# A change to a kernel

A Trainium2 kernel in raw Bass. Each change is traced through the code before it is run; then its result is given, and at the end why.

## The inputs

From the reference program:

~~~python
kernel_name = 'mk_cond_resid_d2_seqx_r4_1578d0'
~~~

The reference program's inputs, by name, type and shape:

~~~text
x: float32 [8, 256, 1024]
condB_coeff: float32 [8]
itok_B_0_23: int32 [8]
mask_Bx4096x4096_ik1: int32 [8, 1024, 1024]
L0_cond_W: float32 [1024, 1024]
L0_cond_b: float32 [1024]
L1_cond_W: float32 [1024, 1024]
L1_cond_b: float32 [1024]
L1_cond_lora_As: float32 [32, 1024, 16]
L1_cond_lora_Bs: float32 [32, 16, 1024]
~~~

## The kernel

This version passes the check below.

~~~python
from contextlib import ExitStack
import concourse.bass as bass
from concourse import mybir
ALU = mybir.AluOpType
ACT = mybir.ActivationFunctionType
F32 = mybir.dt.float32
F32R = mybir.dt.float32r
I32 = mybir.dt.int32
P = 128
BANK = 512
RING = 4
SCALING = 2.0
def cond_residual_two_layers(nc, x, coeff, slot_ids, mask, w0, b0, w1, b1, lora_a, lora_b, out):
    NB, T, D = x.shape
    SLOTS, _, R = lora_a.shape
    KT = D // P
    ST = T // P
    NH = D // BANK
    PAIR = BANK // T
    XG = KT // PAIR
    OG = ST * NH
    WCH = 4
    WG = 2 * KT
    W0C = D // WCH
    LR = 3 * 2 * R
    KS = LR + 2
    assert PAIR == 2 and ST == 2 and NH == 2 and XG == 4 and OG == 4 and LR == 96
    with ExitStack() as ctx:
        def sb(name, shape, dt):
            return ctx.enter_context(nc.sbuf_tensor(name, shape, dt))
        def sem(name):
            return ctx.enter_context(nc.semaphore(name))
        ident = sb("ident", [P, P], F32)
        coeff_all = sb("coeff_all", [P, NB], F32)
        coeff_pairs = sb("coeff_pairs", [P, NB, 2], F32)
        coeff_now = sb("coeff_now", [P, 2], F32)
        ids = sb("ids", [1, NB], I32)
        b0_rows = sb("b0_rows", [KT, P], F32)
        b0_cols = sb("b0_cols", [P, KT], F32)
        w_stage = sb("w_stage", [P, 2, D * W0C // P], F32)
        w0_t = sb("w0_t", [P, KT, D], F32)
        w1_hi = sb("w1_hi", [P, KT, D], F32R)
        w1_lo = sb("w1_lo", [P, KT, D], F32R)
        masks = sb("masks", [P, RING, D], I32)
        sums = masks[:].bitcast(F32)
        wc_hi = sb("wc_hi", [P, RING, D], F32R)
        wc_lo = sb("wc_lo", [P, RING, D], F32R)
        x_rows = sb("x_rows", [P, ST, D], F32)
        x_hi = sb("x_hi", [P, KT, T], F32R)
        x_lo = sb("x_lo", [P, KT, T], F32R)
        y_hi = sb("y_hi", [P, KT, T], F32R)
        y_lo = sb("y_lo", [P, KT, T], F32R)
        a_raw = sb("a_raw", [P, KT, R], F32)
        a_parts = sb("a_parts", [P, KT, 3, 2 * R], F32R)
        b_raw = sb("b_raw", [P, D], F32)
        b_stack = sb("b_stack", [P, D], F32R)
        h_stack = sb("h_stack", [P, T], F32R)
        z_rows = sb("z_rows", [P, OG, BANK], F32)
        y_ps = [ctx.enter_context(nc.psum_tensor(f"y_ps{j}", [P, BANK], F32)) for j in range(XG)]
        z_ps = [ctx.enter_context(nc.psum_tensor(f"z_ps{j}", [P, BANK], F32)) for j in range(2)]
        t_ps = [ctx.enter_context(nc.psum_tensor(f"t_ps{j}", [P, BANK], F32)) for j in range(2)]
        consts_in = sem("consts_in")
        ids_in = sem("ids_in")
        b1_in = sem("b1_in")
        x_half_in = [sem(f"x_half_in{j}") for j in range(2)]
        x_in = sem("x_in")
        w_in = [sem(f"w_in{j}") for j in range(3)]
        mask_in = [sem(f"mask_in{j}") for j in range(RING)]
        lora_in = sem("lora_in")
        z_out = [sem(f"z_out{g}") for g in range(OG)]
        ident_zero = sem("ident_zero")
        ident_done = sem("ident_done")
        pairs_done = sem("pairs_done")
        b1_done = sem("b1_done")
        ones_done = sem("ones_done")
        diag_done = sem("diag_done")
        lora_hi_done = sem("lora_hi_done")
        lora_lo_done = sem("lora_lo_done")
        b0_ps = sem("b0_ps")
        b0_done = sem("b0_done")
        wt_ps = sem("wt_ps")
        w0_left = sem("w0_left")
        w0_right = sem("w0_right")
        w1_hi_done = sem("w1_hi_done")
        w1_lo_done = sem("w1_lo_done")
        xt_ps = sem("xt_ps")
        x_hi_done = sem("x_hi_done")
        x_lo_done = sem("x_lo_done")
        coeff_set = sem("coeff_set")
        signed_done = sem("signed_done")
        sum_done = sem("sum_done")
        wc_hi_done = sem("wc_hi_done")
        wc_lo_done = sem("wc_lo_done")
        block_used = sem("block_used")
        y_full = sem("y_full")
        y_hi_done = sem("y_hi_done")
        y_lo_done = sem("y_lo_done")
        h_full = sem("h_full")
        h_hi_done = sem("h_hi_done")
        h_lo_done = sem("h_lo_done")
        z_full = sem("z_full")
        z_done = sem("z_done")
        x_v = x.rearrange("b (s p) d -> b p s d", p=P)
        mask_v = mask.rearrange("b (k p) o -> b k p o", p=P)
        out_v = out.rearrange("b (s p) (h n) -> b s h p n", p=P, n=BANK)
        w0_v = w0.rearrange("(a p) (q c) -> q p a c", p=P, c=W0C)
        w1_v = w1.rearrange("(h a p) (q c) -> h q p a c", p=P, h=NH, c=BANK)
        la_v = lora_a.rearrange("s (k p) r -> s p k r", p=P)
        stages = [w_stage[:, 0], w_stage[:, 1], z_rows[:].rearrange("p g n -> p (g n)")]
        w_chunks = [stages[j % 3].rearrange("p (a c) -> p a c", c=W0C if j < WCH else BANK) for j in range(2 * WCH)]
        t_bank = (0, 1, 1, 0)
        def need(eng, s, n):
            if not (isinstance(n, int) and n <= 0):
                eng.wait_ge(s, n)
        def weight_bank(j):
            if j < WG:
                return z_ps[j % 2]
            return (z_ps + t_ps)[j % 4] if j < WG + KT else y_ps[j % 4]
        def block_read(eng, b, k):
            if k < 0:
                b, k = b - 1, k + KT
            if isinstance(b, int) and b < 0:
                return
            if k == KT - 1:
                eng.wait_ge(y_full, XG * b + XG)
            else:
                eng.wait_ge(block_used, (KT - 1) * b + k + 1)
        block = ctx.enter_context(nc.Block())
        @block.sync
        def _(sp):
            def load_x(b):
                need(sp, xt_ps, XG * b)
                sp.dma_start(x_rows[:], x_v[bass.ds(b, 1)].rearrange("a p s d -> (a p) s d")).then_inc(x_in, 16)
            def load_mask(b, k):
                need(sp, wc_lo_done, KT * b + k - RING + 1)
                sp.dma_start(masks[:, k % RING, :],
                             mask_v[bass.ds(b, 1), k].rearrange("a p o -> (a p) o")).then_inc(mask_in[k % RING], 16)
            def load_weight(j):
                need(sp, wt_ps, 4 * (j - 2))
                src = w0_v[j] if j < WCH else w1_v[(j - WCH) // 2, (j - WCH) % 2]
                sp.dma_start(w_chunks[j], src).then_inc(w_in[j % 3], 16)
            def load_lora(b):
                slot = sp.value_load(ids[0:1, bass.ds(b, 1)], min_val=0, max_val=SLOTS - 1)
                need(sp, lora_lo_done, 4 * b)
                sp.dma_start(a_raw[:], la_v[bass.ds(slot, 1)].rearrange("a p k r -> (a p) k r")).then_inc(lora_in, 16)
                for j in range(6):
                    sp.dma_start(b_raw[j * R:(j + 1) * R, :],
                                 lora_b[bass.ds(slot, 1)].rearrange("a r o -> (a r) o")).then_inc(lora_in, 16)
            for h in range(2):
                sp.dma_start(x_rows[:, :, h * D // 2:(h + 1) * D // 2],
                             x_v[0][:, :, h * D // 2:(h + 1) * D // 2]).then_inc(x_half_in[h], 16)
            load_weight(0)
            load_mask(0, 0)
            load_weight(1)
            for k in range(1, RING):
                load_mask(0, k)
            load_weight(2)
            load_weight(3)
            load_mask(0, 4)
            load_mask(0, 5)
            load_weight(4)
            load_mask(0, 6)
            load_mask(0, 7)
            load_weight(5)
            load_mask(1, 0)
            sp.wait_ge(ids_in, 16)
            load_lora(0)
            load_x(1)
            load_weight(6)
            load_mask(1, 1)
            load_weight(7)
            for k in range(2, KT):
                load_mask(1, k)
            with sp.Fori(1, NB - 1) as b:
                load_lora(b)
                load_x(b + 1)
                for k in range(KT):
                    load_mask(b + 1, k)
            load_lora(NB - 1)
        @block.gpsimd
        def _(pool):
            pool.memset(ident[:], 0.0).then_inc(ident_zero, 1)
            pool.wait_ge(ident_zero, 1)
            pool.affine_select(out=ident[:], in_=ident[:], compare_op=ALU.not_equal, fill=1.0, base=0,
                               pattern=[[-1, P]], channel_multiplier=1).then_inc(ident_done, 1)
            pool.wait_ge(consts_in, 32)
            pool.tensor_scalar(coeff_pairs[:, :, 0], coeff_all[:], 2.0, None, ALU.mult).then_inc(pairs_done, 1)
            pool.tensor_scalar(coeff_pairs[:, :, 1], coeff_all[:], -1.0, None, ALU.mult).then_inc(pairs_done, 1)
            pool.wait_ge(ident_done, 1)
            def raise_diagonal(j):
                pool.wait_ge(w_in[j % 3], 16 * (j // 3 + 1))
                if j < WCH:
                    per = W0C // P
                    blocks = [w_chunks[j][:, j * per + n, n * P:(n + 1) * P] for n in range(per)]
                else:
                    h, q = divmod(j - WCH, 2)
                    blocks = [w_chunks[j][:, n, n * P:(n + 1) * P] for n in range(BANK // P)] if h == q else []
                for blk in blocks:
                    pool.tensor_tensor(blk, blk, ident[:], ALU.add).then_inc(diag_done, 1)
            for j in range(WCH):
                raise_diagonal(j)
            pool.wait_ge(diag_done, 8)
            pool.wait_ge(b1_in, 32)
            pool.tensor_copy(b_stack[LR:KS, :], b_raw[LR:KS, :]).then_inc(b1_done, 1)
            pool.wait_ge(b1_done, 1)
            pool.tensor_tensor(b_stack[LR:KS, :], b_raw[LR:KS, :], b_stack[LR:KS, :].bitcast(F32),
                               ALU.subtract).then_inc(b1_done, 1)
            pool.wait_ge(b1_done, 2)
            pool.tensor_copy(b_stack[LR:LR + 1, :], b_raw[LR:LR + 1, :]).then_inc(b1_done, 1)
            pool.wait_ge(b1_done, 3)
            for j in range(WCH, 2 * WCH):
                raise_diagonal(j)
            def lora_low(b):
                pool.wait_ge(lora_hi_done, 4 * (b + 1))
                for n in range(3):
                    pool.tensor_tensor(a_parts[:, :, n, R:2 * R], a_raw[:],
                                       a_parts[:, :, n, 0:R].bitcast(F32), ALU.subtract).then_inc(lora_lo_done, 1)
                pool.wait_ge(lora_lo_done, 4 * b + 3)
                pool.tensor_tensor(b_stack[4 * R:LR, :], b_raw[4 * R:LR, :],
                                   b_stack[4 * R:LR, :].bitcast(F32), ALU.subtract).then_inc(lora_lo_done, 1)
            with pool.Fori(0, NB) as b:
                lora_low(b)
        @block.tensor
        def _(pe):
            def weight_group(j):
                c, g = divmod(j, 4)
                if g == 0:
                    pe.wait_ge(w_in[c % 3], 16 * (c // 3 + 1))
                    pe.wait_ge(diag_done, (2, 4, 6, 8, 12, 12, 12, 16)[c])
                bank = weight_bank(j)
                if j < WG + 2:
                    need(pe, (w0_left, w0_right)[j % 2], j // 2)
                elif j < WG + 4:
                    pe.wait_ge(x_lo_done, XG)
                elif WG + KT <= j < WG + KT + 4:
                    pe.wait_ge(y_lo_done, PAIR * (j - WG - KT + 1))
                else:
                    pe.wait_ge(w1_lo_done, j - WG - 3)
                for n in range(4):
                    blk = (w_chunks[c][:, (g % 2) * 4 + n, (g // 2) * P:(g // 2 + 1) * P] if c < WCH
                           else w_chunks[c][:, n, g * P:(g + 1) * P])
                    ins = pe.transpose(bank[:, n * P:(n + 1) * P], blk, ident[:])
                ins.then_inc(wt_ps, 1)
            def x_group(b, g):
                if isinstance(b, int) and b == 0:
                    pe.wait_ge(x_half_in[g // 2], 16)
                elif g == 0:
                    pe.wait_ge(x_in, 16 * b)
                if isinstance(b, int) and b == 1 and g < 2:
                    pe.wait_ge(w1_lo_done, 7 + g)
                if g == 2:
                    pe.wait_ge(x_lo_done, XG * b + 2)
                if g == 3:
                    pe.wait_ge(x_lo_done, XG * b + 1)
                    need(pe, h_lo_done, b)
                bank = t_ps[t_bank[g]]
                for n in range(PAIR):
                    for s in range(ST):
                        ins = pe.transpose(bank[:, n * T + s * P:n * T + (s + 1) * P],
                                           x_rows[:, s, (PAIR * g + n) * P:(PAIR * g + n + 1) * P], ident[:])
                ins.then_inc(xt_ps, 1)
            def layer0_block(b, k):
                if k == 0:
                    pe.wait_ge(x_lo_done, XG * (b + 1))
                    need(pe, y_lo_done, KT * b)
                pe.wait_ge(wc_lo_done, KT * b + k + 1)
                for o in range(KT):
                    acc = y_ps[o // PAIR][:, (o % PAIR) * T:(o % PAIR + 1) * T]
                    for n, (w, xs) in enumerate(((wc_hi, x_hi), (wc_hi, x_lo), (wc_lo, x_hi))):
                        ins = pe.matmul(acc, w[:, k % RING, o * P:(o + 1) * P], xs[:, k, :],
                                        start=(k == 0 and o % PAIR == 0 and n == 0),
                                        stop=(k == KT - 1 and n == 2), skip_group_check=True)
                    if k == KT - 1 and o % PAIR == PAIR - 1:
                        ins.then_inc(y_full, 1)
                if k < KT - 1:
                    ins.then_inc(block_used, 1)
            def layer1_group(b, g, ks=range(KT), first=False):
                s, h = g % ST, g // ST
                if g == 0 and first:
                    pe.wait_ge(w1_lo_done, WG // 2)
                if g == 2 and first:
                    pe.wait_ge(w1_lo_done, WG)
                if ks[0] == 0:
                    need(pe, z_done, OG * b + g - 1)
                for k in ks:
                    if g == 0:
                        pe.wait_ge(y_lo_done, KT * b + k + 1)
                    for n, (ys, w) in enumerate(((y_hi, w1_hi), (y_hi, w1_lo), (y_lo, w1_hi))):
                        pe.matmul(z_ps[g % 2][:], ys[:, k, s * P:(s + 1) * P], w[:, k, h * BANK:(h + 1) * BANK],
                                  start=(k == 0 and n == 0), stop=False)
            def lora_hidden(b, first, last):
                if first:
                    pe.wait_ge(ones_done, 1)
                    pe.wait_ge(b1_done, 3)
                pe.wait_ge(lora_lo_done, 4 * (b + 1))
                if not last:
                    pe.wait_ge(x_lo_done, XG * (b + 1) + 1)
                for k in range(KT):
                    for n, ys in enumerate((y_hi, y_lo)):
                        ins = pe.matmul(t_ps[0][0:LR, 0:T], a_parts[:, k].rearrange("p n r -> p (n r)"), ys[:, k, :],
                                        start=(k == 0 and n == 0), stop=(k == KT - 1 and n == 1))
                ins.then_inc(h_full, 1)
            def close_group(b, g):
                s, h = g % ST, g // ST
                if g == 0:
                    pe.wait_ge(h_lo_done, b + 1)
                    pe.wait_ge(h_hi_done, b + 1)
                pe.matmul(z_ps[g % 2][:], h_stack[0:KS, s * P:(s + 1) * P], b_stack[0:KS, h * BANK:(h + 1) * BANK],
                          start=False, stop=True).then_inc(z_full, 1)
            def batch(b, first=False, last=False):
                for k in range(KT):
                    layer0_block(b, k)
                    if first:
                        for j in (range(2 * k + 6, 2 * k + 8) if k < 5 else range(4 * k - 4, 4 * k) if k < 7 else ()):
                            weight_group(j)
                if not last:
                    x_group(b + 1, 0)
                    x_group(b + 1, 1)
                layer1_group(b, 0, first=first)
                if first:
                    for j in range(24, 28):
                        weight_group(j)
                lora_hidden(b, first, last)
                layer1_group(b, 1, range(KT // 2))
                close_group(b, 0)
                if first:
                    for j in range(28, 32):
                        weight_group(j)
                layer1_group(b, 1, range(KT // 2, KT))
                close_group(b, 1)
                if not last:
                    x_group(b + 1, 2)
                    x_group(b + 1, 3)
                for g in (2, 3):
                    layer1_group(b, g, first=first)
                    close_group(b, g)
            pe.wait_ge(ident_done, 1)
            for g in range(XG):
                x_group(0, g)
            for j in range(4):
                weight_group(j)
            pe.wait_ge(consts_in, 32)
            pe.transpose(y_ps[0][:, 0:KT], b0_rows[:], ident[0:KT, 0:KT]).then_inc(b0_ps, 1)
            weight_group(4)
            weight_group(5)
            pe.wait_ge(b0_done, 1)
            batch(0, first=True)
            with pe.Fori(1, NB - 1) as b:
                batch(b)
            batch(NB - 1, last=True)
        @block.scalar
        def _(act):
            def set_coeff(b):
                need(act, signed_done, KT * b)
                act.activation(coeff_now[:], coeff_pairs[:, bass.ds(b, 1), :].rearrange("p a n -> p (a n)"),
                               ACT.Copy).then_inc(coeff_set, 1)
                act.wait_ge(coeff_set, b + 1)
            def signed_mask(b, k):
                act.wait_ge(mask_in[k % RING], 16 * (2 * b + k // RING + 1))
                act.activation(sums[:, k % RING, :], masks[:, k % RING, :], ACT.Identity,
                               bias=coeff_now[:, 1:2], scale=coeff_now[:, 0:1]).then_inc(signed_done, 1)
            def weights_high(b, k):
                act.wait_ge(sum_done, KT * b + k + 1)
                block_read(act, b, k - RING)
                act.activation(wc_hi[:, k % RING, :], sums[:, k % RING, :], ACT.Copy).then_inc(wc_hi_done, 1)
            def step(b, k, more=True):
                if k < KT - 1:
                    signed_mask(b, k + 1)
                elif more:
                    set_coeff(b + 1)
                    signed_mask(b + 1, 0)
                weights_high(b, k)
            def x_high(b, g):
                act.wait_ge(xt_ps, XG * b + g + 1)
                act.activation(x_hi[:, PAIR * g:PAIR * (g + 1), :], t_ps[t_bank[g]][:].rearrange(
                    "p (n t) -> p n t", n=PAIR), ACT.Copy).then_inc(x_hi_done, 1)
            def w0_left_copy(k):
                act.wait_ge(wt_ps, 2 * k + 1)
                act.activation(w0_t[:, k, 0:BANK], weight_bank(2 * k)[:], ACT.Copy).then_inc(w0_left, 1)
            def w1_high(j):
                act.wait_ge(wt_ps, j + 1)
                h, k = divmod(j - WG, KT)
                act.activation(w1_hi[:, k, h * BANK:(h + 1) * BANK], weight_bank(j)[:],
                               ACT.Copy).then_inc(w1_hi_done, 1)
            def y_high(b, g):
                act.wait_ge(y_full, XG * b + g + 1)
                for o in range(PAIR * g, PAIR * (g + 1)):
                    act.activation(y_hi[:, o, :], y_ps[g][:, (o % PAIR) * T:(o % PAIR + 1) * T], ACT.Identity,
                                   bias=b0_cols[:, o:o + 1]).then_inc(y_hi_done, 1)
            def h_high(b):
                act.wait_ge(h_full, b + 1)
                act.activation(h_stack[0:LR, :], t_ps[0][0:LR, 0:T], ACT.Copy, scale=SCALING).then_inc(h_hi_done, 1)
            def z_copy(b, g):
                act.wait_ge(z_full, OG * b + g + 1)
                need(act, z_out[g], 16 * b)
                act.activation(z_rows[:, g, :], z_ps[g % 2][:], ACT.Copy).then_inc(z_done, 1)
            def store(b, g):
                s, h = g % ST, g // ST
                act.wait_ge(z_done, OG * b + g + 1)
                act.dma_start(out_v[bass.ds(b, 1), s, h].rearrange("a p n -> (a p) n"),
                              z_rows[:, g, :]).then_inc(z_out[g], 16)
            def lora_high(b):
                act.wait_ge(lora_in, 16 * 7 * (b + 1))
                need(act, z_full, OG * b)
                for n in range(3):
                    act.activation(a_parts[:, :, n, 0:R], a_raw[:], ACT.Copy).then_inc(lora_hi_done, 1)
                act.activation(b_stack[0:LR, :], b_raw[0:LR, :], ACT.Copy).then_inc(lora_hi_done, 1)
            def batch(b, first=False, last=False):
                for k in range(0 if first else RING, KT):
                    step(b, k, not last and not first)
                    if first and k < KT - 2:
                        w0_left_copy(k + 2)
                    if first and k >= KT - 2:
                        for j in range(4 * k - 8, 4 * k - 4):
                            w1_high(j)
                    if k == RING + 1 and not first:
                        lora_high(b)
                for g in range(XG):
                    y_high(b, g)
                if not last:
                    x_high(b + 1, 0)
                    x_high(b + 1, 1)
                if first:
                    lora_high(b)
                    set_coeff(b + 1)
                    signed_mask(b + 1, 0)
                if not last:
                    step(b + 1, 0)
                    step(b + 1, 1)
                if first:
                    for j in range(24, 28):
                        w1_high(j)
                h_high(b)
                if first:
                    for j in range(28, 32):
                        w1_high(j)
                if not last:
                    step(b + 1, 2)
                z_copy(b, 0)
                store(b, 0)
                z_copy(b, 1)
                if not last:
                    x_high(b + 1, 2)
                    x_high(b + 1, 3)
                store(b, 1)
                if not last:
                    step(b + 1, 3)
                for g in (2, 3):
                    z_copy(b, g)
                    store(b, g)
            act.dma_start(coeff_all[:], coeff.rearrange("(a n) -> a n", a=1).to_broadcast([P, NB])).then_inc(consts_in, 16)
            act.dma_start(b0_rows[:], b0.rearrange("(k p) -> k p", p=P)).then_inc(consts_in, 16)
            act.dma_start(ids[:], slot_ids.rearrange("(a n) -> a n", a=1)).then_inc(ids_in, 16)
            for j in range(2):
                act.dma_start(b_raw[LR + j:LR + j + 1, :], b1.rearrange("(a n) -> a n", a=1)).then_inc(b1_in, 16)
            x_high(0, 0)
            x_high(0, 1)
            act.wait_ge(pairs_done, 2)
            set_coeff(0)
            x_high(0, 2)
            x_high(0, 3)
            signed_mask(0, 0)
            w0_left_copy(0)
            w0_left_copy(1)
            act.wait_ge(b0_ps, 1)
            act.activation(b0_cols[:], y_ps[0][:, 0:KT], ACT.Copy).then_inc(b0_done, 1)
            act.wait_ge(b0_done, 1)
            batch(0, first=True)
            with act.Fori(1, NB - 1) as b:
                batch(b)
            batch(NB - 1, last=True)
            for g in range(OG):
                act.wait_ge(z_out[g], 16 * NB)
        @block.vector
        def _(dve):
            def weights_sum(b, k):
                dve.wait_ge(signed_done, KT * b + k + 1)
                if isinstance(b, int) and b == 0:
                    dve.wait_ge(w0_left, k + 1)
                    dve.wait_ge(w0_right, k + 1)
                dve.tensor_tensor(sums[:, k % RING, :], sums[:, k % RING, :], w0_t[:, k, :],
                                  ALU.add).then_inc(sum_done, 1)
            def weights_low(b, k):
                dve.wait_ge(wc_hi_done, KT * b + k + 1)
                dve.wait_ge(sum_done, KT * b + k + 1)
                dve.tensor_tensor(wc_lo[:, k % RING, :], sums[:, k % RING, :],
                                  wc_hi[:, k % RING, :].bitcast(F32), ALU.subtract).then_inc(wc_lo_done, 1)
            def step(b, k, more=True):
                if k < KT - 1:
                    weights_sum(b, k + 1)
                elif more:
                    weights_sum(b + 1, 0)
                weights_low(b, k)
            def w0_right_copy(k):
                dve.wait_ge(wt_ps, 2 * k + 2)
                dve.tensor_copy(w0_t[:, k, BANK:D], weight_bank(2 * k + 1)[:]).then_inc(w0_right, 1)
            def x_low(b, g):
                dve.wait_ge(x_hi_done, XG * b + g + 1)
                dve.tensor_tensor(x_lo[:, PAIR * g:PAIR * (g + 1), :],
                                  t_ps[t_bank[g]][:].rearrange("p (n t) -> p n t", n=PAIR),
                                  x_hi[:, PAIR * g:PAIR * (g + 1), :].bitcast(F32),
                                  ALU.subtract).then_inc(x_lo_done, 1)
            def w1_low(j):
                dve.wait_ge(w1_hi_done, j - WG + 1)
                h, k = divmod(j - WG, KT)
                dve.tensor_tensor(w1_lo[:, k, h * BANK:(h + 1) * BANK], weight_bank(j)[:],
                                  w1_hi[:, k, h * BANK:(h + 1) * BANK].bitcast(F32),
                                  ALU.subtract).then_inc(w1_lo_done, 1)
            def y_low(b, g):
                dve.wait_ge(y_hi_done, KT * b + PAIR * (g + 1))
                for o in range(PAIR * g, PAIR * (g + 1)):
                    dve.scalar_tensor_tensor(out=y_lo[:, o, :], in0=y_ps[g][:, (o % PAIR) * T:(o % PAIR + 1) * T],
                                             scalar=b0_cols[:, o:o + 1], in1=y_hi[:, o, :].bitcast(F32),
                                             op0=ALU.add, op1=ALU.subtract).then_inc(y_lo_done, 1)
            def h_low(b):
                dve.wait_ge(h_hi_done, b + 1)
                dve.scalar_tensor_tensor(out=h_stack[2 * R:4 * R, :], in0=t_ps[0][2 * R:4 * R, 0:T], scalar=SCALING,
                                         in1=h_stack[2 * R:4 * R, :].bitcast(F32),
                                         op0=ALU.mult, op1=ALU.subtract).then_inc(h_lo_done, 1)
            def batch(b, first=False, last=False):
                for k in range(0 if first else RING, KT):
                    step(b, k, not last and not first)
                    if first and k < KT - 2:
                        w0_right_copy(k + 2)
                    if first and k >= KT - 2:
                        for j in range(4 * k - 8, 4 * k - 4):
                            w1_low(j)
                for g in range(XG):
                    y_low(b, g)
                if not last:
                    x_low(b + 1, 0)
                    x_low(b + 1, 1)
                    if first:
                        weights_sum(b + 1, 0)
                    step(b + 1, 0)
                    step(b + 1, 1)
                if first:
                    for j in range(24, 28):
                        w1_low(j)
                h_low(b)
                if first:
                    for j in range(28, 32):
                        w1_low(j)
                if not last:
                    step(b + 1, 2)
                    x_low(b + 1, 2)
                    x_low(b + 1, 3)
                    step(b + 1, 3)
            dve.memset(h_stack[LR:P, :].bitcast(F32), 1.0).then_inc(ones_done, 1)
            for g in range(XG):
                x_low(0, g)
            w0_right_copy(0)
            weights_sum(0, 0)
            w0_right_copy(1)
            dve.wait_ge(b0_done, 1)
            batch(0, first=True)
            with dve.Fori(1, NB - 1) as b:
                batch(b)
            batch(NB - 1, last=True)
def kernel(x, condB_coeff, itok_B_0_23, mask_Bx4096x4096_ik1, L0_cond_W, L0_cond_b, L1_cond_W, L1_cond_b,
           L1_cond_lora_As, L1_cond_lora_Bs):
    import numpy as np
    import concourse.bacc as bacc
    from concourse.bass_utils import run_bass_kernel_spmd
    nc = bacc.Bacc("TRN2", target_bir_lowering=False, num_devices=1, dynamic_dma_scratch_size=1024)
    given = {"x": x, "coeff": condB_coeff, "slot_ids": itok_B_0_23, "mask": mask_Bx4096x4096_ik1,
             "w0": L0_cond_W, "b0": L0_cond_b, "w1": L1_cond_W, "b1": L1_cond_b,
             "lora_a": L1_cond_lora_As, "lora_b": L1_cond_lora_Bs}
    arrays, args = {}, []
    for name, a in given.items():
        a = np.ascontiguousarray(a)
        arrays[f"in_{name}"] = a
        args.append(nc.dram_tensor(f"in_{name}", a.shape, mybir.dt.from_np(a.dtype), kind="ExternalInput").ap())
    args.append(nc.dram_tensor("out", arrays["in_x"].shape, F32, kind="ExternalOutput").ap())
    cond_residual_two_layers(nc, *args)
    result = run_bass_kernel_spmd(nc, [arrays], core_ids=[0])
    return result.results[0]["out"]
~~~

## The check

Each version is built for the chip and then run in the instruction-level simulator with its race detector on. The run must end, and the outputs must be finite and agree with the reference within bounds. A version can fail by a data race, a semaphore race, a deadlock, NaN or inf, wrong values, a read of memory that it has not written, or a refusal by the build. The simulator fills memory that was never written with NaN and refuses most reads of bytes that still belong to an earlier tile. The race detector takes semaphore waits and drains, with what follows from them, as order. Queue order serves between TensorE's matmuls and transposes, except in the row-tile case below; on another engine it does not order a compute instruction's write after an earlier compute instruction's read, whatever the distance. It also counts as data races, when nothing orders them, two engines on one PSUM bank and 32-partition quadrant, reads included; two matmuls from different row tiles of one tiling mode into one bank and quadrant; and two Pool instructions in which different Q7 cores both read or both write the same 16 partitions, the cores being counted from each operand's start partition. A wait on an engine's compute instruction covers its earlier compute instructions. Most reads of SBUF or PSUM bytes last written under another tensor's name are refused, padding included.

## Change 1, to the kernel above

~~~diff
--- before.py
+++ after.py
@@ -19,9 +19,8 @@
     PAIR = BANK // T
     XG = KT // PAIR
     OG = ST * NH
-    WCH = 4
     WG = 2 * KT
-    W0C = D // WCH
+    W1C = 2 * NH
     LR = 3 * 2 * R
     KS = LR + 2
     assert PAIR == 2 and ST == 2 and NH == 2 and XG == 4 and OG == 4 and LR == 96
@@ -37,7 +36,7 @@
         ids = sb("ids", [1, NB], I32)
         b0_rows = sb("b0_rows", [KT, P], F32)
         b0_cols = sb("b0_cols", [P, KT], F32)
-        w_stage = sb("w_stage", [P, 2, D * W0C // P], F32)
+        w_stage = sb("w_stage", [P, 2, 2 * D], F32)
         w0_t = sb("w0_t", [P, KT, D], F32)
         w1_hi = sb("w1_hi", [P, KT, D], F32R)
         w1_lo = sb("w1_lo", [P, KT, D], F32R)
@@ -62,9 +61,10 @@
         consts_in = sem("consts_in")
         ids_in = sem("ids_in")
         b1_in = sem("b1_in")
-        x_half_in = [sem(f"x_half_in{j}") for j in range(2)]
+        x_part_in = [sem(f"x_part_in{g}") for g in range(XG)]
         x_in = sem("x_in")
-        w_in = [sem(f"w_in{j}") for j in range(3)]
+        w0_in = [sem(f"w0_in{k}") for k in range(KT)]
+        w1_in = [sem(f"w1_in{c}") for c in range(W1C)]
         mask_in = [sem(f"mask_in{j}") for j in range(RING)]
         lora_in = sem("lora_in")
         z_out = [sem(f"z_out{g}") for g in range(OG)]
@@ -103,11 +103,13 @@
         x_v = x.rearrange("b (s p) d -> b p s d", p=P)
         mask_v = mask.rearrange("b (k p) o -> b k p o", p=P)
         out_v = out.rearrange("b (s p) (h n) -> b s h p n", p=P, n=BANK)
-        w0_v = w0.rearrange("(a p) (q c) -> q p a c", p=P, c=W0C)
+        w0_v = w0.rearrange("(a p) (q c) -> q p a c", p=P, c=P)
         w1_v = w1.rearrange("(h a p) (q c) -> h q p a c", p=P, h=NH, c=BANK)
         la_v = lora_a.rearrange("s (k p) r -> s p k r", p=P)
         stages = [w_stage[:, 0], w_stage[:, 1], z_rows[:].rearrange("p g n -> p (g n)")]
-        w_chunks = [stages[j % 3].rearrange("p (a c) -> p a c", c=W0C if j < WCH else BANK) for j in range(2 * WCH)]
+        w0_blocks = [stages[k // 2 % 3][:, k % 2 * D:(k % 2 + 1) * D].rearrange("p (a c) -> p a c", c=P)
+                     for k in range(KT)]
+        w1_chunks = [stages[(c + 1) % 3].rearrange("p (a c) -> p a c", c=BANK) for c in range(W1C)]
         t_bank = (0, 1, 1, 0)
         def need(eng, s, n):
             if not (isinstance(n, int) and n <= 0):
@@ -135,10 +137,12 @@
                 need(sp, wc_lo_done, KT * b + k - RING + 1)
                 sp.dma_start(masks[:, k % RING, :],
                              mask_v[bass.ds(b, 1), k].rearrange("a p o -> (a p) o")).then_inc(mask_in[k % RING], 16)
-            def load_weight(j):
-                need(sp, wt_ps, 4 * (j - 2))
-                src = w0_v[j] if j < WCH else w1_v[(j - WCH) // 2, (j - WCH) % 2]
-                sp.dma_start(w_chunks[j], src).then_inc(w_in[j % 3], 16)
+            def load_w0(k):
+                need(sp, wt_ps, 2 * (k // 2 * 2 - 4))
+                sp.dma_start(w0_blocks[k], w0_v[k]).then_inc(w0_in[k], 16)
+            def load_w1(c):
+                sp.wait_ge(wt_ps, 4 * (c + 2))
+                sp.dma_start(w1_chunks[c], w1_v[c // 2, c % 2]).then_inc(w1_in[c], 16)
             def load_lora(b):
                 slot = sp.value_load(ids[0:1, bass.ds(b, 1)], min_val=0, max_val=SLOTS - 1)
                 need(sp, lora_lo_done, 4 * b)
@@ -146,29 +150,29 @@
                 for j in range(6):
                     sp.dma_start(b_raw[j * R:(j + 1) * R, :],
                                  lora_b[bass.ds(slot, 1)].rearrange("a r o -> (a r) o")).then_inc(lora_in, 16)
-            for h in range(2):
-                sp.dma_start(x_rows[:, :, h * D // 2:(h + 1) * D // 2],
-                             x_v[0][:, :, h * D // 2:(h + 1) * D // 2]).then_inc(x_half_in[h], 16)
-            load_weight(0)
-            load_mask(0, 0)
-            load_weight(1)
-            for k in range(1, RING):
-                load_mask(0, k)
-            load_weight(2)
-            load_weight(3)
+            XC = D // XG
+            for g in range(XG):
+                sp.dma_start(x_rows[:, :, g * XC:(g + 1) * XC],
+                             x_v[0][:, :, g * XC:(g + 1) * XC]).then_inc(x_part_in[g], 16)
+                load_w0(g)
+                load_mask(0, g)
+            load_w0(4)
+            load_w0(5)
+            load_w0(6)
             load_mask(0, 4)
+            load_w0(7)
             load_mask(0, 5)
-            load_weight(4)
+            load_w1(0)
             load_mask(0, 6)
             load_mask(0, 7)
-            load_weight(5)
+            load_w1(1)
             load_mask(1, 0)
             sp.wait_ge(ids_in, 16)
             load_lora(0)
             load_x(1)
-            load_weight(6)
+            load_w1(2)
             load_mask(1, 1)
-            load_weight(7)
+            load_w1(3)
             for k in range(2, KT):
                 load_mask(1, k)
             with sp.Fori(1, NB - 1) as b:
@@ -187,19 +191,11 @@
             pool.tensor_scalar(coeff_pairs[:, :, 0], coeff_all[:], 2.0, None, ALU.mult).then_inc(pairs_done, 1)
             pool.tensor_scalar(coeff_pairs[:, :, 1], coeff_all[:], -1.0, None, ALU.mult).then_inc(pairs_done, 1)
             pool.wait_ge(ident_done, 1)
-            def raise_diagonal(j):
-                pool.wait_ge(w_in[j % 3], 16 * (j // 3 + 1))
-                if j < WCH:
-                    per = W0C // P
-                    blocks = [w_chunks[j][:, j * per + n, n * P:(n + 1) * P] for n in range(per)]
-                else:
-                    h, q = divmod(j - WCH, 2)
-                    blocks = [w_chunks[j][:, n, n * P:(n + 1) * P] for n in range(BANK // P)] if h == q else []
-                for blk in blocks:
-                    pool.tensor_tensor(blk, blk, ident[:], ALU.add).then_inc(diag_done, 1)
-            for j in range(WCH):
-                raise_diagonal(j)
-            pool.wait_ge(diag_done, 8)
+            for k in range(KT):
+                pool.wait_ge(w0_in[k], 16)
+                blk = w0_blocks[k][:, k, :]
+                pool.tensor_tensor(blk, blk, ident[:], ALU.add).then_inc(diag_done, 1)
+            pool.wait_ge(diag_done, KT)
             pool.wait_ge(b1_in, 32)
             pool.tensor_copy(b_stack[LR:KS, :], b_raw[LR:KS, :]).then_inc(b1_done, 1)
             pool.wait_ge(b1_done, 1)
@@ -208,8 +204,11 @@
             pool.wait_ge(b1_done, 2)
             pool.tensor_copy(b_stack[LR:LR + 1, :], b_raw[LR:LR + 1, :]).then_inc(b1_done, 1)
             pool.wait_ge(b1_done, 3)
-            for j in range(WCH, 2 * WCH):
-                raise_diagonal(j)
+            for c in (0, 3):
+                pool.wait_ge(w1_in[c], 16)
+                for n in range(4):
+                    blk = w1_chunks[c][:, n, n * P:(n + 1) * P]
+                    pool.tensor_tensor(blk, blk, ident[:], ALU.add).then_inc(diag_done, 1)
             def lora_low(b):
                 pool.wait_ge(lora_hi_done, 4 * (b + 1))
                 for n in range(3):
@@ -223,10 +222,18 @@
         @block.tensor
         def _(pe):
             def weight_group(j):
-                c, g = divmod(j, 4)
-                if g == 0:
-                    pe.wait_ge(w_in[c % 3], 16 * (c // 3 + 1))
-                    pe.wait_ge(diag_done, (2, 4, 6, 8, 12, 12, 12, 16)[c])
+                if j < WG:
+                    k, h = divmod(j, 2)
+                    src = [w0_blocks[k][:, 4 * h + n, :] for n in range(4)]
+                    if h == 0:
+                        pe.wait_ge(w0_in[k], 16)
+                        pe.wait_ge(diag_done, k + 1)
+                else:
+                    c, g = divmod(j - WG, 4)
+                    src = [w1_chunks[c][:, n, g * P:(g + 1) * P] for n in range(4)]
+                    if g == 0:
+                        pe.wait_ge(w1_in[c], 16)
+                        pe.wait_ge(diag_done, KT + (4, 4, 4, 8)[c])
                 bank = weight_bank(j)
                 if j < WG + 2:
                     need(pe, (w0_left, w0_right)[j % 2], j // 2)
@@ -237,13 +244,11 @@
                 else:
                     pe.wait_ge(w1_lo_done, j - WG - 3)
                 for n in range(4):
-                    blk = (w_chunks[c][:, (g % 2) * 4 + n, (g // 2) * P:(g // 2 + 1) * P] if c < WCH
-                           else w_chunks[c][:, n, g * P:(g + 1) * P])
-                    ins = pe.transpose(bank[:, n * P:(n + 1) * P], blk, ident[:])
+                    ins = pe.transpose(bank[:, n * P:(n + 1) * P], src[n], ident[:])
                 ins.then_inc(wt_ps, 1)
             def x_group(b, g):
                 if isinstance(b, int) and b == 0:
-                    pe.wait_ge(x_half_in[g // 2], 16)
+                    pe.wait_ge(x_part_in[g], 16)
                 elif g == 0:
                     pe.wait_ge(x_in, 16 * b)
                 if isinstance(b, int) and b == 1 and g < 2:
@@ -260,8 +265,9 @@
                                            x_rows[:, s, (PAIR * g + n) * P:(PAIR * g + n + 1) * P], ident[:])
                 ins.then_inc(xt_ps, 1)
             def layer0_block(b, k):
+                if k % PAIR == 0:
+                    pe.wait_ge(x_lo_done, XG * b + k // PAIR + 1)
                 if k == 0:
-                    pe.wait_ge(x_lo_done, XG * (b + 1))
                     need(pe, y_lo_done, KT * b)
                 pe.wait_ge(wc_lo_done, KT * b + k + 1)
                 for o in range(KT):
@@ -311,6 +317,8 @@
                 for k in range(KT):
                     layer0_block(b, k)
                     if first:
+                        if k < 2:
+                            x_group(0, k + 2)
                         for j in (range(2 * k + 6, 2 * k + 8) if k < 5 else range(4 * k - 4, 4 * k) if k < 7 else ()):
                             weight_group(j)
                 if not last:
@@ -335,10 +343,10 @@
                     layer1_group(b, g, first=first)
                     close_group(b, g)
             pe.wait_ge(ident_done, 1)
-            for g in range(XG):
+            for g in range(2):
                 x_group(0, g)
-            for j in range(4):
-                weight_group(j)
+                weight_group(2 * g)
+                weight_group(2 * g + 1)
             pe.wait_ge(consts_in, 32)
             pe.transpose(y_ps[0][:, 0:KT], b0_rows[:], ident[0:KT, 0:KT]).then_inc(b0_ps, 1)
             weight_group(4)
@@ -363,13 +371,16 @@
                 act.wait_ge(sum_done, KT * b + k + 1)
                 block_read(act, b, k - RING)
                 act.activation(wc_hi[:, k % RING, :], sums[:, k % RING, :], ACT.Copy).then_inc(wc_hi_done, 1)
-            def step(b, k, more=True):
+            def step(b, k, more=True, first=False):
+                if first and k == 0:
+                    weights_high(b, k)
                 if k < KT - 1:
                     signed_mask(b, k + 1)
                 elif more:
                     set_coeff(b + 1)
                     signed_mask(b + 1, 0)
-                weights_high(b, k)
+                if not (first and k == 0):
+                    weights_high(b, k)
             def x_high(b, g):
                 act.wait_ge(xt_ps, XG * b + g + 1)
                 act.activation(x_hi[:, PAIR * g:PAIR * (g + 1), :], t_ps[t_bank[g]][:].rearrange(
@@ -407,7 +418,9 @@
                 act.activation(b_stack[0:LR, :], b_raw[0:LR, :], ACT.Copy).then_inc(lora_hi_done, 1)
             def batch(b, first=False, last=False):
                 for k in range(0 if first else RING, KT):
-                    step(b, k, not last and not first)
+                    step(b, k, not last and not first, first)
+                    if first and k < 2:
+                        x_high(0, k + 2)
                     if first and k < KT - 2:
                         w0_left_copy(k + 2)
                     if first and k >= KT - 2:
@@ -426,6 +439,7 @@
                     signed_mask(b + 1, 0)
                 if not last:
                     step(b + 1, 0)
+                if not last and not first:
                     step(b + 1, 1)
                 if first:
                     for j in range(24, 28):
@@ -434,6 +448,7 @@
                 if first:
                     for j in range(28, 32):
                         w1_high(j)
+                    step(b + 1, 1)
                 if not last:
                     step(b + 1, 2)
                 z_copy(b, 0)
@@ -454,13 +469,11 @@
             for j in range(2):
                 act.dma_start(b_raw[LR + j:LR + j + 1, :], b1.rearrange("(a n) -> a n", a=1)).then_inc(b1_in, 16)
             x_high(0, 0)
-            x_high(0, 1)
             act.wait_ge(pairs_done, 2)
             set_coeff(0)
-            x_high(0, 2)
-            x_high(0, 3)
             signed_mask(0, 0)
             w0_left_copy(0)
+            x_high(0, 1)
             w0_left_copy(1)
             act.wait_ge(b0_ps, 1)
             act.activation(b0_cols[:], y_ps[0][:, 0:KT], ACT.Copy).then_inc(b0_done, 1)
@@ -485,12 +498,15 @@
                 dve.wait_ge(sum_done, KT * b + k + 1)
                 dve.tensor_tensor(wc_lo[:, k % RING, :], sums[:, k % RING, :],
                                   wc_hi[:, k % RING, :].bitcast(F32), ALU.subtract).then_inc(wc_lo_done, 1)
-            def step(b, k, more=True):
+            def step(b, k, more=True, first=False):
+                if first and k == 0:
+                    weights_low(b, k)
                 if k < KT - 1:
                     weights_sum(b, k + 1)
                 elif more:
                     weights_sum(b + 1, 0)
-                weights_low(b, k)
+                if not (first and k == 0):
+                    weights_low(b, k)
             def w0_right_copy(k):
                 dve.wait_ge(wt_ps, 2 * k + 2)
                 dve.tensor_copy(w0_t[:, k, BANK:D], weight_bank(2 * k + 1)[:]).then_inc(w0_right, 1)
@@ -519,7 +535,9 @@
                                          op0=ALU.mult, op1=ALU.subtract).then_inc(h_lo_done, 1)
             def batch(b, first=False, last=False):
                 for k in range(0 if first else RING, KT):
-                    step(b, k, not last and not first)
+                    step(b, k, not last and not first, first)
+                    if first and k < 2:
+                        x_low(0, k + 2)
                     if first and k < KT - 2:
                         w0_right_copy(k + 2)
                     if first and k >= KT - 2:
@@ -541,16 +559,17 @@
                 if first:
                     for j in range(28, 32):
                         w1_low(j)
+                    step(b + 1, 1)
                 if not last:
                     step(b + 1, 2)
                     x_low(b + 1, 2)
                     x_low(b + 1, 3)
                     step(b + 1, 3)
             dve.memset(h_stack[LR:P, :].bitcast(F32), 1.0).then_inc(ones_done, 1)
-            for g in range(XG):
-                x_low(0, g)
+            x_low(0, 0)
             w0_right_copy(0)
             weights_sum(0, 0)
+            x_low(0, 1)
             w0_right_copy(1)
             dve.wait_ge(b0_done, 1)
             batch(0, first=True)
~~~

### Trace

1. The diff, hunk by hunk.
- Constants: `WCH` and `W0C` go, `W1C = 4` comes; `w_stage` becomes `[P, 2, 2 * D]`.
- Semaphores: `x_part_in[4]`, `w0_in[8]`, `w1_in[4]` replace `x_half_in` and `w_in`.
- Views: `w0_v` with 128 columns per block, `w0_blocks`, `w1_chunks` over the same three stages.
- Sync: `load_w0`, `load_w1`, a new load order.
- Pool: diagonal adds per block (8) and for w1 chunks 0 and 3 (8 more).
- Tensor: `weight_group` sources and waits; `x_group(0, 2)` and `(0, 3)` move after `layer0_block(0, 0)` and `(0, 1)`; `layer0_block` waits `x_lo_done` per pair.
- Scalar: `step` reordered at first k=0; `x_high(0, 2..3)` moved into batch 0; batch 0's `step(b + 1, 1)` moved after `w1_high(28..31)`.
- Vector: the same `step` reorder; `x_low` moved; `step(b + 1, 1)` added after `w1_low(28..31)`.

2. Stage sizes: the old width was D*256/128 = 2048 floats, and 2*D is 2048. No growth. `w0_blocks[k]` is 1024 floats as 8 x 128; two fit in a stage. `w1_chunks[c]` is 4 x 512 = 2048 floats. All fit.

3. Is w0 still transposed properly? Block k holds columns k*128 of all row blocks a. Group j=2k+h transposes a = 4h..4h+3 into the bank, and `w0_left_copy(k)`/`w0_right_copy(k)` store columns 0..511 and 512..1023 of `w0_t[:, k]`. The diagonal is a=k, matching `w0_blocks[k][:, k, :]`. For w1, the diagonal chunks have h == q, which are c=0 and c=3. Correct.

4. Are stages overwritten too early? `load_w0(6)` and `(7)` wait `wt_ps` 4, after groups 0..3 read blocks 0 and 1 in stage 0. `load_w1(0)` goes to stage 1 and waits 8 (blocks 2, 3: groups 4..7). `load_w1(1)`, stage 2, waits 12 (blocks 4, 5: groups 8..11). `load_w1(2)`, stage 0, waits 16. `load_w1(3)`, stage 1, waits 20, when groups 16..19 have consumed chunk 0. The Pool writes precede these reads through `diag_done`: k+1 for w0, then 12 and 16. Each new DMA semaphore has one DMA and one threshold of 16, the full count the Trainium skill's DMA page requires. Closed.

5. Does the start-up progress? PE runs x groups 0 and 1 with weight groups 0..3. Group 2 waits `w0_left` 1, given by `w0_left_copy(0)`; group 3 waits `w0_right` 1. Groups 4 and 5 wait for 2, given before batch 0. `layer0_block(0, 0)` needs `x_lo_done` 1 and `wc_lo_done` 1. ACT does `weights_high(0, 0)` first in step 0, DVE `weights_low(0, 0)` first. Then `x_group(0, 2)` waits `x_lo_done` 2, met before batch 0, and writes `t_ps[1]`, last read by `x_low(0, 1)`. `x_group(0, 3)` writes `t_ps[0]` after `x_lo_done` 1. Blocks k=2, 4, 6 wait for 2, 3, 4. DVE `weights_sum(0, 2)` needs `w0_left` 3, made in ACT's iteration 0 after `x_high(0, 2)`, whose producer PE issues after block 0. No cycle.

6. Do the masks let SP go on? `load_mask(0, 4)` waits `wc_lo_done` 1, `(0, 5)` 2, `(0, 6)` 3, `(0, 7)` 4, `(1, 0)` 5. Weight loads between them need `wt_ps` 4, 4, 8, 12. Groups 8 and 9 follow block 1, and groups 10 and 11 follow block 2, so 12 arrives from blocks fed by masks 0..2. Mask (0, 3) is already loaded. Closed. Groups 18 and 19 on `t_ps` wait `x_lo_done` 4; met.

7. Middle of batch 0. ACT and DVE handle w1 groups 16..19 at k=6 and 20..23 at k=7, giving `w1_lo_done` 8. `x_group(1, 0)` and `(1, 1)` wait 7 and 8. Then y copies, and `x_low(1, 0)`, `(1, 1)`. PE's `layer1_group(0, 0)` has its `w1_lo_done` 8 and `y_lo_done` up to 8.

8. The moved `step(b + 1, 1)`: is it moved alike on both engines? On ACT in batch 0 the early call is guarded by `if not last and not first:`, and the call now follows `w1_high(28..31)`. On DVE the diff adds `step(b + 1, 1)` after `w1_low(31)`, but the block with `weights_sum(b + 1, 0)`, `step(b + 1, 0)`, `step(b + 1, 1)` under `if not last:` lies between hunks and is untouched. DVE therefore runs `step(1, 1)` early and again later.

9. What does the early DVE call wait for? `weights_sum(1, 2)` waits `signed_done` 8*1+2+1 = 11. ACT's increments: masks (0, 0)..(0, 7) give 8, `signed_mask(1, 0)` gives 9, `step(1, 0)` with `signed_mask(1, 1)` gives 10. The 11th is `signed_mask(1, 2)`, inside ACT's `step(1, 1)`, after `w1_high(28..31)`. DVE stops here with 10.

10. Can ACT reach that call without DVE? `w1_high(24..27)` needs `wt_ps` 25..28. PE groups 24..27 wait `y_lo_done` 2, 4, 6, 8, all met, so ACT copies those. PE's `lora_hidden(0)` waits `x_lo_done` 5, which `x_low(1, 0)` gave, and `lora_lo_done` 4 from Pool, fed by `lora_high(0)` already issued on ACT. It raises `h_full`; `h_high(0)` runs. ACT then waits `wt_ps` 29 in `w1_high(28)`.

11. Can PE issue group 28? Before it stands `close_group(0, 0)`, which waits `h_lo_done` 1. That comes from DVE's `h_low(0)`, behind the early `step(1, 1)` and `w1_low(24..27)`. Even past that, group 28 waits `w1_lo_done` 9 from `w1_low(24)`, also behind it. So DVE waits on ACT (`signed_done` 11), ACT waits on PE (`wt_ps` 29), PE waits on DVE (`h_lo_done` 1).

12. Can another increment break the ring? `signed_done` is raised only in ACT's `signed_mask`, `h_lo_done` only in `h_low`, `wt_ps` only in `weight_group`. None is on another engine. The cycle stands on every schedule.

13. Anything earlier? The second DVE `step(1, 1)` would repeat a sum, `sums += w0_t`, and skew the counts, but it is never reached. In the early part, PSUM handoffs `t_ps`, `z_ps` and `y_ps[0]` (via `b0_done`) were ordered in steps 5 to 7. The ring slot writes of `wc_hi` for (1, 0) wait `block_used` 5. Nothing found before the stall.

14. Forecast: the weight restaging and x reordering hold. The first fault, certain on every schedule, is the three-engine cycle at the end of batch 0 caused by DVE keeping its early `step(b + 1, 1)` while ACT delays the matching one. The run should hang, before the duplicated sum can give wrong values.

Verdict before the run: it deadlocks (chance of passing: 2 in 100).

### Result

The version deadlocked.

~~~text
DeadlockException: Deadlock detected!
simulate(): machine quiescent with 14 timeline(s) still parked — deadlock:
  Core 0: DVE waits for ACT, ACT waits for PE, PE waits for DVE.
  The program has branches, so an instruction said to be still to come may never run.
  Core 0: DVE is stuck at I-2185 (TensorTensor, kernel.py:494): signed_done (Sem148) is 10 and must be >= 11. ACT I-1767 (Activation, kernel.py:368) would add 1, but comes 4 instructions after I-1759, where ACT is stuck; 13 more instructions would add to it.
  Core
~~~

## Trying a fix

Steps 8 to 11 found this fault. I-2185 is `weights_sum(1, 2)` in DVE's early `step(b + 1, 1)`, holding `signed_done` 10 against 11. The printed DVE, ACT, PE ring matches step 11; the message is cut afterwards. DVE's early call needs ACT's `not first` guard.

~~~diff
--- before.py
+++ after.py
@@ -552,5 +552,6 @@
                         weights_sum(b + 1, 0)
                     step(b + 1, 0)
-                    step(b + 1, 1)
+                    if not first:
+                        step(b + 1, 1)
                 if first:
                     for j in range(24, 28):
~~~

In batch 0 DVE now goes from `step(1, 0)` to `w1_low(24..27)` and `h_low(0)`, so `h_lo_done` reaches 1 and PE can issue group 28. The late `step(1, 1)` then pairs with ACT's and runs once, so the counts `sum_done` and `wc_lo_done` agree. Later batches keep the early call. The remaining risk is a fault in the restaging or the moved x groups that the stall hid; the recount of their waits shows none. Chance of passing: 92 in 100.

The patched version passed the check.

The pass confirms that batch 0 ends without the ring and that the restaging and the moved x groups hold in the simulator; the patched version was not run on a chip. The patch cures the fault: DVE keeps the late `step(1, 1)`, like ACT. It gives up no part of the change, only DVE's early call in batch 0, which had to wait for ACT's delayed mask in any case. No other printed place needs mending.

## Why change 1 failed

Each engine runs its own queue in order, so a wait can be met only if the increment it needs does not itself lie behind that wait, through whatever other engines. Before the change, ACT and DVE both made the early call, and ACT's `signed_mask(1, 2)` stood ahead of `w1_high(24..31)`. A chip would hang as well; the Trainium skill's page on debugging hangs names unsatisfiable semaphore waits as a cause (not run).

The trace in hindsight. Steps 8 to 11 decided it, and the result bears them out. ACT's distance of 4 instructions fits `w1_high(28)`, as step 10 had it: its remaining copies and the `signed_mask(1, 2)` that follows them.

Step 13 is false in saying that steps 5 to 7 ordered the handoff of `y_ps[0]`: none of them takes up `b0_done`. The order itself is there, because PE waits for `b0_done` 1 before `batch(0, first=True)`; the verdict is untouched.

The second fault of step 13, the repeated sum, was never reached, and the patched version does not have it.

To carry over. When a step shared by two engines is moved behind other work in one special batch, check on each engine that the old call is removed or guarded as well as the new one added, then count the semaphore at the first duplicated call.
